# A change to a kernel

A Trainium2 kernel in raw Bass. Each change is traced through the code before it is run; then its result is given, and at the end why.

## The inputs

From the reference program:

~~~python
kernel_name = 'mk_gnn_preln_d1_gnn_r8_2806d4'
_drawn_inputs = setup_inputs
def setup_inputs(seed: int=0):
    np.random.seed(seed)
    _w = jnp.asarray
    def _rec_inputs():
        import jax
        import jax.numpy as jnp
        _gk = jax.random.key(seed)
        x = -0.000202 + 1 * jax.random.normal(jax.random.fold_in(_gk, 1), (12500, 64), jnp.float32)
        src = jax.random.randint(jax.random.fold_in(_gk, 2), (400000,), 0, 12500, jnp.int32)
        dst = jax.random.randint(jax.random.fold_in(_gk, 3), (400000,), 0, 12500, jnp.int32)
        _o = jnp.argsort(dst, stable=True)
        src = src[_o]
        dst = dst[_o]
        return (x, src, dst)
    x, src, dst = _rec_inputs()
    def _L0_gnn_setup():
        import jax, jax.numpy as jnp
        import numpy as np
        N_NODES = 12500
        N_EDGES = 200000
        IN_CH = 64
        OUT_CH = 64
        key = jax.random.key(seed)
        k1, k2, k3, k4 = jax.random.split(key, 4)
        x = jax.random.normal(k1, (N_NODES, IN_CH), dtype=jnp.float32)
        edge_index = jax.random.randint(k2, (2, N_EDGES), 0, N_NODES, dtype=jnp.int64)
        W1 = jax.random.normal(k3, (2 * IN_CH, OUT_CH), dtype=jnp.float32) * (1.0 / np.sqrt(2 * IN_CH))
        b1 = jnp.zeros((OUT_CH,), dtype=jnp.float32)
        W2 = jax.random.normal(k4, (OUT_CH, OUT_CH), dtype=jnp.float32) * (1.0 / np.sqrt(OUT_CH))
        b2 = jnp.zeros((OUT_CH,), dtype=jnp.float32)
        return {'x': x, 'edge_index': edge_index, 'W1': W1, 'b1': b1, 'W2': W2, 'b2': b2}
    _L0_gnn_all = _L0_gnn_setup()
    _L0_gnn_in = {k: v for k, v in _L0_gnn_all.items() if k in ('W1', 'b1', 'W2', 'b2')}
    del _L0_gnn_all
    return {'x': x, 'src': src, 'dst': dst, 'L0_gnn_W1': _L0_gnn_in['W1'], 'L0_gnn_b1': _L0_gnn_in['b1'], 'L0_gnn_W2': _L0_gnn_in['W2'], 'L0_gnn_b2': _L0_gnn_in['b2']}
def setup_inputs(seed=0):
    import zlib
    import numpy as np
    out = dict(_drawn_inputs(seed))
    spreads = {'L0_gnn_b1': (0.0, 0.1), 'L0_gnn_b2': (0.0, 0.1)}
    factors = {}
    for name, (base, spread) in spreads.items():
        noise = np.random.default_rng([zlib.crc32(name.encode()), seed]).standard_normal(out[name].shape)
        drawn = base * np.exp(spread * noise) if base else spread * noise
        out[name] = jnp.asarray(drawn.astype(out[name].dtype))
    for name, factor in factors.items():
        out[name] = (out[name] * factor).astype(out[name].dtype)
    return out
~~~

## The kernel

This version passes the check below. Parts that the changes do not touch are left out, as marked.

~~~python
from contextlib import ExitStack
import concourse.bass as bass
from concourse import mybir
F32 = mybir.dt.float32
BF16 = mybir.dt.bfloat16
FP16 = mybir.dt.float16
I32 = mybir.dt.int32
ALU = mybir.AluOpType
ACT = mybir.ActivationFunctionType
AX_X = mybir.AxisListType.X
FLT_MAX = 3.4028234663852886e38
EPS = 1e-5
P = 128
def edge_conv(nc, x, src, dst, W1, b1, W2, b2, out):
    N, C = x.shape
    E = src.shape[0]
    TILES = E // P
    CHUNK = 12
    RING = 18
    CHUNKS = TILES // CHUNK
    TAIL = TILES - CHUNKS * CHUNK
    assert E == P * TILES and 0 < TAIL <= 8 and TAIL % 2 == 1
    W = CHUNK * C
    GROUP = 8
    GROUPS = (CHUNK + GROUP - 1) // GROUP
    NP = 125
    NJ = N // NP
    SPARE = 96
    SPRAY = 112
    assert NP * NJ == N
    PIECES, PJ = 5, NJ // 5
    BLOCK = 160
    SAMPLES = E // BLOCK
    SCOLS = SAMPLES // NP
    SHALF = SCOLS // 2
    TO_WHOLE = 1.5 * (1 << 23)
    assert SCOLS * NP == SAMPLES
    BLK_RING = 28
    BATCH = 10
    SEARCHES = NJ + 1
    AE_RING = 2
    ZW = 2500
    ZEROS = TILES * C // ZW
    assert ZEROS * ZW == TILES * C
    ZQ = 4
    assert ZEROS % ZQ == 0
    OUT_OF_RANGE = float(1 << 22)
    OCTET = 8
    PAGES = -(-N // (OCTET * P))
    PARTS = 3
    QUARTER = 32
    assert N - (PAGES - 1) * OCTET * P <= OCTET * QUARTER and PARTS * QUARTER <= P
    KEYS_AHEAD, MATCH_AHEAD, PICK_AHEAD, CHOOSE_AHEAD = 5, 4, 3, 2
    FREE = 2
    PRESET_AT = 5
    PREFIX = 14
    FIRST_PICK = PICK_AHEAD
    def picks_in(c):
        return FIRST_PICK <= c < CHUNKS
    def pick_number(c):
        return c - FIRST_PICK
    def picks_below(c):
        return max(0, min(c, CHUNKS) - FIRST_PICK)
    def gathered_tiles(c):
        return (CHUNK - 1 if picks_in(c) else CHUNK) if c < CHUNKS else TAIL
    def gathered_count(c):
        return 16 * sum(gathered_tiles(d) for d in range(c % RING, c + 1, RING))
    BATCHED = 13
    BATCHES = -(-(CHUNKS + 1) // BATCHED)
    SRC_RING = 3
    SPLIT_AHEAD, FLAGS_AHEAD = KEYS_AHEAD + 2, 4
    MARKS = 2 * BATCHED
    assert CHUNKS % BATCHED == 0
    PAGES_FIRST = PAGES // 2 + 1
    with ExitStack() as ctx:
        def sb(name, shape, dt=F32):
            return ctx.enter_context(nc.sbuf_tensor(name, shape, dt))
        def psum(name, shape, dt=F32):
            return ctx.enter_context(nc.psum_tensor(name, shape, dt))
        def sem(name):
            return ctx.enter_context(nc.semaphore(name))
        a_table = nc.dram_tensor("a_table", [N, C], F32).ap()
        b_table = nc.dram_tensor("b_table", [N, C], F32).ap()
        a_edges = nc.dram_tensor("a_edges", [E, C], F32).ap()
        states = nc.dram_tensor("states", [E, C], F32).ap()
        rows = sb("rows", [P, RING, W])
        a_fill = sb("a_fill", [P, AE_RING, W])
        state = sb("state", [P, 2, W])
        zt = sb("zt", [P, GROUPS, 512])
        src_idx = sb("src_idx", [P, SRC_RING, BATCHED, CHUNK], I32)
        same = sb("same", [P, TILES])
        keep = sb("keep", [P, 2, 2, BATCHED * CHUNK])
        dst_all = sb("dst_all", [P, TILES + 1], I32)
        shared = sb("shared", [P, PAGES * PARTS * OCTET * C // 2])
# ... lines 95 to 99 left out
        a_rows = sb("a_rows", [P, NJ, C])
# ... lines 101 to 110 left out
        b2_rows = sb("b2_rows", [P, C])
        dst_rows = rows[:, 0:5, :].rearrange("p s w -> p (s w)").bitcast(I32)[:, 0:SCOLS * BLOCK]
        smp_i = dst_rows.rearrange("p (m k) -> p m k", k=BLOCK)[:, :, 0]
        smp = sb("smp", [P, 4, SCOLS])
# ... lines 115 to 120 left out
        column = marks[:, 2, :, 0:SEARCHES]
        ones_b = sb("ones_b", [P, SEARCHES], BF16)
        nid_i = sb("nid_i", [P, SEARCHES], I32)
        nid_half = sb("nid_half", [P, SEARCHES])
        blk = sb("blk", [P, SEARCHES])
        blk_idx = sb("blk_idx", [P, SEARCHES], I32)
        below = sb("below", [P, SEARCHES])
        first = sb("first", [P, SEARCHES])
        empty = sb("empty", [P, NJ])
        first_idx = sb("first_idx", [P, NJ], I32)
        last_idx = sb("last_idx", [P, NJ], I32)
        tmp_n = sb("tmp_n", [P, NJ])
        stat = sb("stat", [P, PIECES, 5, PJ])
        eps = sb("eps", [P, 1])
        lane = sb("lane", [P, 12])
        lane_i = sb("lane_i", [P, 2], I32)
        diag = sb("diag", [P, 2, P])
        caps = sb("caps", [C, 2, P])
        carry = sb("carry", [C, P])
        carry_cap = sb("carry_cap", [C, P])
        head = sb("head", [P, C])
        head_new = sb("head_new", [P, C])
        first_dst = sb("first_dst", [P, 1], I32)
        page_i = sb("page_i", [P, PAGES], I32)
# ... lines 145 to 158 left out
        ps_t = psum("ps_t", [P, GROUPS, 512])
        ps_m = psum("ps_m", [P, GROUPS, 512])
        ps_s = psum("ps_s", [P, 512])
        ps_g = psum("ps_g", [P, 2, 512])
        ps_x = psum("ps_x", [P, 512])
        ps_k = [ps_s[:, 0:P], ps_x[:, 0:P]]
        x_loaded = [sem(f"x_loaded{q}") for q in range(PIECES)]
        weights_loaded = sem("weights_loaded")
        w2_loaded = sem("w2_loaded")
        samples_loaded = sem("samples_loaded")
        dst_loaded = sem("dst_loaded")
        zero_row_set = sem("zero_row_set")
        zeros_stored = [sem(f"zeros_stored{s}") for s in range(ZQ)]
        w2_cleared = sem("w2_cleared")
        pool_const = sem("pool_const")
        pool_step = sem("pool_step")
        pool_ranks = sem("pool_ranks")
        dve_step = sem("dve_step")
        fill_step = sem("fill_step")
# ... lines 178 to 196 left out
        scatter_ready = sem("scatter_ready")
        a_scattered = sem("a_scattered")
# ... lines 199 to 212 left out
        relu_done = sem("relu_done")
        messages = sem("messages")
        state_stored = [sem(f"state_stored{s}") for s in range(2)]
        last_turned = sem("last_turned")
        carry_ready = sem("carry_ready")
        carry_turned = sem("carry_turned")
        head_loaded = sem("head_loaded")
        head_ready = sem("head_ready")
        head_stored = sem("head_stored")
        maxima_preset = sem("maxima_preset")
        maxima = [sem(f"maxima{g}") for g in range(NJ // BATCH)]
        x_again = sem("x_again")
        out_ready = sem("out_ready")
        out_stored = sem("out_stored")
        page_loaded = [sem(f"page_loaded{s}") for s in range(2)]
        page_part = sem("page_part")
        page_left = sem("page_left")
        table_ready = sem("table_ready")
        picks_set = sem("picks_set")
# ... lines 232 to 248 left out
        ROW_PARTS = ((0, SPRAY), (SPRAY, NP))
        def at(index, column):
            return bass.IndirectOffsetOnAxis(ap=index[:, column:column + 1], axis=0)
        def pairs(tiles):
            return [(k, min(2, tiles - k)) for k in range(0, tiles, 2)]
        def groups(tiles):
            return [(g, min(GROUP, tiles - g * GROUP)) for g in range((tiles + GROUP - 1) // GROUP)]
        block = ctx.enter_context(nc.Block())
        @block.sync
        def _(sp):
            for a, b in ROW_PARTS:
                sp.dma_start(dst_rows[a:b, :], dst.rearrange("(p k) -> p k", p=NP)[a:b, :]).then_inc(samples_loaded, 16)
            for q in range(PIECES):
                for a, b in ROW_PARTS:
                    sp.dma_start(xs[a:b, q * PJ:(q + 1) * PJ, :],
                                 x_nodes[a:b, q * PJ:(q + 1) * PJ, :]).then_inc(x_loaded[q], 16)
            def load_src(q):
                tiles = min(BATCHED * CHUNK, TILES - q * BATCHED * CHUNK)
                sp.dma_start(src_idx[:, q % SRC_RING, :, :].rearrange("p k t -> p (k t)")[:, 0:tiles],
                             src_lanes[:, q * BATCHED * CHUNK:q * BATCHED * CHUNK + tiles]
                             ).then_inc(src_loaded[q % SRC_RING], 16)
            for q in range(SRC_RING):
                load_src(q)
            sp.dma_start(dst_all[:, 1:], dst_lanes).then_inc(dst_loaded, 16)
            sp.wait_ge(zero_row_set, 1)
            for z in range(ZEROS):
                if z >= ZQ:
                    sp.wait_ge(zeros_stored[z % ZQ], 16 * (z // ZQ))
                sp.dma_start(a_lanes[:, z * ZW:(z + 1) * ZW], zero_rows).then_inc(zeros_stored[z % ZQ], 16)
            for s in range(ZQ):
                sp.wait_ge(zeros_stored[s], 16 * ZEROS // ZQ)
            sp.wait_ge(a_scattered, 16 * NJ)
            sp.wait_ge(page_part, PAGES * PARTS)
            for c in range(CHUNKS + 1):
                if c % BATCHED == 1 and SRC_RING <= c // BATCHED + 2 < BATCHES:
                    q = c // BATCHED + 2
                    over = (q - SRC_RING) * BATCHED + BATCHED - 1
                    sp.wait_ge(gathered[over % RING], gathered_count(over))
                    sp.wait_ge(keys_split, q - SRC_RING + 1)
                    load_src(q)
                tiles = CHUNK if c < CHUNKS else TAIL
                if c >= 1:
                    sp.wait_ge(fill_step, (c - 1) * CHUNK + 1)
                sp.dma_start(a_fill[:, c % AE_RING, 0:tiles * C],
                             a_lanes[:, c * W:c * W + tiles * C]).then_inc(a_loaded[c % AE_RING], 16)
            sp.wait_ge(picked, picks_below(CHUNKS) + FREE)
            sp.wait_ge(head_stored, 16)
            for a, b in ROW_PARTS:
                sp.dma_start(xs[a:b, :, :], x_nodes[a:b, :, :]).then_inc(x_again, 16)
            for g in range(NJ // BATCH):
                sp.wait_ge(out_ready, g + 1)
                for a, b in ROW_PARTS:
                    sp.dma_start(out_nodes[a:b, g * BATCH:(g + 1) * BATCH, :],
                                 a_rows[a:b, g * BATCH:(g + 1) * BATCH, :]).then_inc(out_stored, 16)
            sp.wait_ge(out_stored, 32 * (NJ // BATCH))
        @block.gpsimd
        def _(pool):
            nc.gpsimd.iota(rank_i[:, :], pattern=[[1, P + 1]], base=0, channel_multiplier=0).then_inc(pool_ranks, 1)
            nc.gpsimd.iota(page_i[:, :], pattern=[[P, PAGES]], base=0, channel_multiplier=1).then_inc(pool_ranks, 1)
            nc.gpsimd.iota(nid_i[0:NP, :], pattern=[[1, SEARCHES]], base=0, channel_multiplier=NJ).then_inc(pool_const, 1)
            nc.gpsimd.memset(ones[:, :], 1.0).then_inc(pool_step, 1)
            nc.gpsimd.memset(ident[:, :], 0.0).then_inc(pool_step, 1)
            nc.gpsimd.iota(lane_i[:, 0:1], pattern=[[0, 1]], base=-1, channel_multiplier=TILES).then_inc(pool_const, 1)
            pool.wait_ge(pool_step, 2)
            nc.gpsimd.affine_select(out=ident[:, :], in_=ident[:, :], compare_op=ALU.not_equal, fill=1.0, base=0,
                                    pattern=[[-1, P]], channel_multiplier=1).then_inc(pool_const, 1)
            for h in range(2):
                pool.dma_start(w1_raw[h * C:(h + 1) * C, :, :],
                               W1.rearrange("(h c) n -> c h n", h=2)).then_inc(weights_loaded, 16)
            pool.dma_start(b1_rows[0:NP, :], b1.rearrange("(o c) -> o c", o=1).to_broadcast((NP, C))
                           ).then_inc(weights_loaded, 16)
            pool.dma_start(b2_rows[0:NP, :], b2.rearrange("(o c) -> o c", o=1).to_broadcast((NP, C))
                           ).then_inc(weights_loaded, 16)
            pool.wait_ge(w2_cleared, 1)
            for h in range(2):
                pool.dma_start(w2_diag[h * C:(h + 1) * C, h, :], W2).then_inc(w2_loaded, 16)
            def gather_chunk(c, done=None):
                q, j = divmod(c, BATCHED)
                if j == 0:
                    pool.wait_ge(src_loaded[q % SRC_RING], (q // SRC_RING + 1) * 16)
                for t in range(gathered_tiles(c)):
                    nc.gpsimd.indirect_dma_start(
                        out=rows[:, c % RING, t * C:(t + 1) * C], out_offset=None,
                        in_=b_table, in_offset=at(src_idx[:, q % SRC_RING, j, :], t)).then_inc(done or gathered[c % RING], 16)
            def search(a, b):
                for j in range(a, min(b, SEARCHES)):
                    if j >= BLK_RING:
                        pool.wait_ge(blk_used, j - BLK_RING + 1)
                    nc.gpsimd.indirect_dma_start(
                        out=blocks[:, j % BLK_RING, :], out_offset=None,
                        in_=dst_blocks, in_offset=at(blk_idx, j)).then_inc(blk_loaded[j % BLK_RING], 16)
            pool.wait_ge(blk_ready, 1)
            search(0, SEARCHES)
            pool.wait_ge(b_stored, 32 * PIECES)
            for c in range(PREFIX):
                gather_chunk(c)
            pool.wait_ge(scatter_ready, 1)
            for s in range(ZQ):
                pool.wait_ge(zeros_stored[s], 16 * ZEROS // ZQ)
            last_edge = pool.to_reg(E - 1)
            def scatter_a(a, b):
                for j in range(a, b):
                    nc.gpsimd.indirect_dma_start(
                        out=a_edges, out_offset=at(first_idx, j), in_=a_rows[:, j, :], in_offset=None,
                        bounds_check=last_edge, oob_is_err=False).then_inc(a_scattered, 16)
            scatter_a(0, BATCH)
            pool.wait_ge(lane_idx_ready, 1)
            pool.wait_ge(a_stored, 32)
            nc.gpsimd.indirect_dma_start(
                out=a_fill[:, AE_RING - 1, W - C:W], out_offset=None,
                in_=a_table, in_offset=at(first_dst, 0)).then_inc(ends_gathered, 16)
            scatter_a(BATCH, NJ)
            for c in range(PREFIX, RING):
                gather_chunk(c)
            for c in range(RING, CHUNKS + 1):
                pool.wait_ge(z_turned, (c - RING + 1) * GROUPS)
                if c < CHUNKS:
                    gather_chunk(c)
                else:
                    gather_chunk(c, ends_gathered)
            pool.wait_ge(state_stored[0], 16 * (CHUNKS // 2 + 1))
            pool.wait_ge(state_stored[1], 16 * (CHUNKS // 2))
            nc.gpsimd.indirect_dma_start(
                out=head[:, :], out_offset=None, in_=states, in_offset=at(lane_i, 1)).then_inc(head_loaded, 16)
            pool.wait_ge(head_ready, 1)
            nc.gpsimd.indirect_dma_start(
                out=states, out_offset=at(lane_i, 1), in_=head_new[:, :], in_offset=None).then_inc(head_stored, 16)
            pool.wait_ge(head_stored, 16)
            pool.wait_ge(maxima_preset, 1)
            for j in range(NJ):
                nc.gpsimd.indirect_dma_start(
                    out=a_rows[:, j, :], out_offset=None, in_=states, in_offset=at(last_idx, j),
                    bounds_check=last_edge, oob_is_err=False).then_inc(maxima[j // BATCH], 16)
        @block.scalar
        def _(act):
            act.dma_start(dst_all[1:P, 0:1], dst_lanes[0:P - 1, TILES - 1:TILES],
                          allow_slow_non_contiguous=True).then_inc(dst_loaded, 16)
            counted = [0]
            def count_blocks(until):
                for j in range(counted[0], until):
                    act.wait_ge(blk_loaded[j % BLK_RING], 16 * (j // BLK_RING + 1))
                    if j >= 2:
                        act.wait_ge(blk_used, j - 1)
                    nc.scalar.activation(junk_act[0:NP, j % 2 * BLOCK:(j % 2 + 1) * BLOCK], blocks[0:NP, j % BLK_RING, :],
                                         ACT.Sign, scale=-1.0, bias=nid_half[0:NP, j:j + 1],
                                         accum_out=below[0:NP, j:j + 1]).then_inc(blk_used, 1)
                counted[0] = until
            def square(q):
                act.wait_ge(centred, q + 1)
                if q >= 1:
                    act.wait_ge(var_ready, q)
                nc.scalar.activation(squares[0:NP, :], xs[0:NP, q * PJ:(q + 1) * PJ, :].rearrange("p j c -> p (j c)"),
                                     ACT.Square).then_inc(squared, 1)
            def deviation(q):
                act.wait_ge(var_ready, q + 1)
                nc.scalar.activation(stat[0:NP, q, 3, :], stat[0:NP, q, 2, :], ACT.Sqrt, scale=1.0 / C,
                                     bias=eps[0:NP, :]).then_inc(sd_ready, 1)
# ... lines 406 to 429 left out
            def load_page(g):
                first_row = g * OCTET * P
                full = min(P, (N - first_row) // OCTET)
                part = b_table[first_row:first_row + full * OCTET, :].rearrange("(l e) c -> l (e c)", e=OCTET)
                rest = (N - first_row) % OCTET if full < P else 0
                for top in range(0, PARTS * QUARTER, QUARTER) if g == PAGES - 1 else (0,):
                    act.dma_start(page[top:top + full, g % 2, :], part).then_inc(page_loaded[g % 2], 16)
                    if rest:
                        act.dma_start(page[top + full:top + full + 1, g % 2, 0:rest * C],
                                      b_table[N - rest:N, :].rearrange("(o e) c -> o (e c)", o=1)
                                      ).then_inc(page_loaded[g % 2], 16)
# ... lines 441 to 444 left out
            for r, s in ROW_PARTS:
                act.dma_start(a_nodes[r:s, :, :], a_rows[r:s, :, :]).then_inc(a_stored, 16)
            act.wait_ge(b_stored, 32 * PIECES)
            act.wait_ge(page_left, 1)
# ... lines 449 to 455 left out
            def flags(q):
                tiles = min(BATCHED * CHUNK, TILES - q * BATCHED * CHUNK)
                now = same[:, q * BATCHED * CHUNK:q * BATCHED * CHUNK + tiles]
                nc.scalar.activation(keep[:, q % 2, 0, 0:tiles], now, ACT.Relu)
                nc.scalar.activation(keep[:, q % 2, 1, 0:tiles], now, ACT.Copy, scale=FLT_MAX).then_inc(keep_ready, 1)
            def spread_keys(c):
                n = pick_number(c)
                q, j = divmod(c, BATCHED)
                act.wait_ge(keys_split, q + 1)
                act.wait_ge(keys_turned, n - 1 + FREE)
                nc.scalar.activation(key_diag[:, n % 2, :], ident_h[:, :], ACT.Copy,
                                     scale=key_octet[:, q % 2, 0, j:j + 1]).then_inc(keys_spread, 1)
            def mask(c):
                n = pick_number(c)
                act.wait_ge(picked, n + 1 + FREE)
                act.wait_ge(octets_marked, c // BATCHED + 1)
                act.wait_ge(chosen, n + FREE)
                for o in range(OCTET):
                    last = nc.scalar.activation(masked[:, o, :], ps_g[:, n % 2, o * C:(o + 1) * C], ACT.Copy,
                                                scale=octet_is[:, c % MARKS, o:o + 1])
                last.then_inc(octet_masked, 1)
            def step(c, k, tiles=CHUNK):
                if (c + FLAGS_AHEAD) % BATCHED == 0 and c >= BATCHED - FLAGS_AHEAD:
                    flags((c + FLAGS_AHEAD) // BATCHED)
                if picks_in(c + KEYS_AHEAD):
                    spread_keys(c + KEYS_AHEAD)
                for g, n in groups(tiles):
                    act.wait_ge(z_turned, c * GROUPS + g + 1)
                    full = n // 2 * P
                    last = nc.scalar.activation(zt[:, g, 0:full], ps_t[:, g, 0:full], ACT.Relu)
                    if n % 2:
                        last = nc.scalar.activation(zt[0:C, g, full:full + P], ps_t[0:C, g, full:full + P], ACT.Relu)
                    last.then_inc(relu_done, 1)
                if picks_in(c + CHOOSE_AHEAD):
                    mask(c + CHOOSE_AHEAD)
                act.wait_ge(max_step, c * CHUNK + tiles + 1)
                act.dma_start(state_lanes[:, c * W:c * W + tiles * C], state[:, k % 2, 0:tiles * C]
                              ).then_inc(state_stored[k % 2], 16)
            for g in range(PAGES):
# ... lines 495 to 498 left out
                for t in range(PARTS):
                    if t >= 1:
                        act.wait_ge(page_left, 1 + g * (PARTS - 1) + t)
                    nc.scalar.activation(table[:, g, t, :], page[:, g % 2, :], ACT.Copy).then_inc(page_part, 1)
                if g + 2 < PAGES:
                    act.wait_ge(page_part, (g + 1) * PARTS)
                    load_page(g + 2)
            act.wait_ge(page_part, PAGES * PARTS)
            for t in range(1, PARTS):
                quarter = slice(t * QUARTER, (t + 1) * QUARTER)
                nc.scalar.activation(table[quarter, PAGES - 1, 0, :], table[quarter, PAGES - 1, t, :],
                                     ACT.Copy).then_inc(table_ready, 1)
            act.wait_ge(same_ready, 1)
            flags(0)
            act.sem_inc(octet_masked, FREE)
            act.sem_inc(keys_spread, FREE)
            for c in range(-KEYS_AHEAD, 0):
                if picks_in(c + KEYS_AHEAD):
                    spread_keys(c + KEYS_AHEAD)
            for c in range(CHUNKS):
                step(c, c)
                if c == PRESET_AT:
                    act.wait_ge(a_scattered, 16 * NJ)
                    nc.scalar.activation(a_rows[0:NP, :, :], b2_rows[0:NP, :].rearrange("p (o c) -> p o c", o=1)
                                         .to_broadcast((NP, NJ, C)), ACT.Copy, scale=-1.0).then_inc(maxima_preset, 1)
            step(CHUNKS, CHUNKS, TAIL)
            act.wait_ge(state_stored[0], 16 * (CHUNKS // 2 + 1))
            act.wait_ge(state_stored[1], 16 * (CHUNKS // 2))
        @block.tensor
        def _(pe):
            for m in range(SCOLS):
                if m % SHALF == 0:
                    pe.wait_ge(samples_marked, m // SHALF + 1)
                nc.tensor.matmul(ps_s[0:NP, 0:SEARCHES], above[0:NP, m, 0:NP], ones_b[0:NP, :], start=m == 0, stop=False)
                last = nc.tensor.matmul(ps_s[0:NP, 0:SEARCHES], inside[0:NP, m, 0:NP], column[0:NP, m, :],
# ... lines 534 to 536 left out
            def turn_h(g):
                if 4 * g % PJ == 0:
                    pe.wait_ge(centred, 4 * g // PJ + 1)
                if g >= 2:
                    pe.wait_ge(ht_ready, g - 1)
                for a in range(2):
                    last = nc.tensor.transpose(ps_t[:, g % 2, a * NP:(a + 1) * NP],
                                               xs[0:NP, 4 * g + 2 * a:4 * g + 2 * a + 2, :].rearrange("p j c -> p (j c)"),
                                               ident[0:NP, 0:NP])
                last.then_inc(ht_ps, 1)
            def products(g):
                pe.wait_ge(ht_ready, g + 1)
                if g >= 2:
                    pe.wait_ge(a_ready, g - 1)
                    pe.wait_ge(b_ready, g - 1)
                for a in range(2):
                    last = nc.tensor.matmul(ps_m[0:NP, g % 2, a * 2 * P:(a + 1) * 2 * P], ht[:, g % 2, a * NP:(a + 1) * NP],
                                            w1_diag[:, :, :, :].rearrange("p h w n -> p (h w n)"), start=True, stop=True)
                last.then_inc(ab_ps, 1)
# ... lines 556 to 570 left out
            def turn_keys(c):
                n = pick_number(c)
                pe.wait_ge(keys_spread, n + 1 + FREE)
                pe.wait_ge(keys_matched, n - 1 + FREE)
                nc.tensor.matmul(ps_k[n % 2], ones_h[:, :], key_diag[:, n % 2, :], start=True, stop=True).then_inc(keys_turned, 1)
            def pick(c, pages):
                n = pick_number(c)
                half = n % 2
                if pages[0] == 0:
                    pe.wait_ge(keys_matched, n + 1 + FREE)
                    pe.wait_ge(octet_masked, n - 1 + FREE)
                for g in pages:
                    for t in range(PARTS if g < PAGES - 1 else 1):
                        last = nc.tensor.matmul(ps_g[:, half, :], key_is[:, half, g, :], table[:, g, t, :],
                                                start=(g, t) == (0, 0), stop=g == PAGES - 1)
                if pages[-1] == PAGES - 1:
                    last.then_inc(picked, 1)
            def step(c, k, tiles=CHUNK):
                for g, n in groups(tiles):
                    pe.wait_ge(z_ready, c * GROUPS + g + 1)
                    for a, m in pairs(n):
                        t = g * GROUP + a
                        last = nc.tensor.transpose(ps_t[0:m * C, g, a * C:a * C + P],
                                                   rows[:, k % RING, t * C:(t + m) * C], ident[:, :])
                    last.then_inc(z_turned, 1)
                if picks_in(c + PICK_AHEAD):
                    pick(c + PICK_AHEAD, range(PAGES_FIRST))
                for g, n in groups(tiles):
                    pe.wait_ge(relu_done, c * GROUPS + g + 1)
                    for a, m in pairs(n):
                        last = nc.tensor.matmul(ps_m[:, g, a * C:(a + m) * C], zt[0:m * C, g, a * C:a * C + P],
                                                w2_pair[0:m * C, 0:m * C], start=True, stop=True)
                    last.then_inc(messages, 1)
                if picks_in(c + KEYS_AHEAD):
                    turn_keys(c + KEYS_AHEAD)
                if picks_in(c + PICK_AHEAD):
                    pick(c + PICK_AHEAD, range(PAGES_FIRST, PAGES))
# ... lines 608 to 616 left out
            step(CHUNKS, CHUNKS, TAIL)
            pe.wait_ge(max_step, CHUNKS * CHUNK + TAIL + 1)
            nc.tensor.transpose(ps_s[0:C, P:2 * P], state[:, 0, (TAIL - 1) * C:TAIL * C], ident[:, :]).then_inc(last_turned, 1)
            pe.wait_ge(carry_ready, 1)
            nc.tensor.transpose(ps_s[:, 2 * P:2 * P + C], carry_cap[:, :], ident[0:C, 0:C]).then_inc(carry_turned, 1)
        @block.vector
        def _(dve):
            steps = [0]
            def link(instruction):
                steps[0] += 1
                instruction.then_inc(dve_step, 1)
                dve.wait_ge(dve_step, steps[0])
            nc.vector.memset(w2_diag[:, :, :], 0.0).then_inc(w2_cleared, 1)
            nc.vector.memset(zero_rows, 0.0).then_inc(zero_row_set, 1)
            nc.vector.memset(blk_idx[:, :], 0)
            nc.vector.memset(ones_b[:, :], 1.0)
            dve.wait_ge(pool_ranks, 2)
            link(nc.vector.tensor_copy(rank[:, :], rank_i[:, :]))
            dve.wait_ge(samples_loaded, 32)
            link(nc.vector.tensor_copy(smp[0:NP, 0, :], smp_i[0:NP, :]))
            link(nc.vector.tensor_scalar(smp[0:NP, 1, :], smp[0:NP, 0, :], 1.0 / NJ, 0.5 / NJ - 0.5, ALU.mult, ALU.add))
            link(nc.vector.tensor_scalar(smp[0:NP, 1, :], smp[0:NP, 1, :], TO_WHOLE, None, ALU.add))
            link(nc.vector.tensor_scalar(smp[0:NP, 2, :], smp[0:NP, 1, :], -TO_WHOLE, None, ALU.add))
            link(nc.vector.scalar_tensor_tensor(smp[0:NP, 3, :], smp[0:NP, 2, :], -float(NJ), smp[0:NP, 0, :],
                                                ALU.mult, ALU.add))
            def nodes(values, n):
                return values[0:NP, 0:n].rearrange("p (o n) -> p o n", o=1).to_broadcast((NP, SHALF, n))
            def samples(k, h, n):
                return smp[0:NP, k, h * SHALF:(h + 1) * SHALF].rearrange("p (m o) -> p m o", o=1).to_broadcast((NP, SHALF, n))
            for h in range(2):
                now = slice(h * SHALF, (h + 1) * SHALF)
                nc.vector.tensor_tensor(inside[0:NP, now, 0:NP], nodes(rank, NP), samples(2, h, NP), ALU.is_equal)
                nc.vector.tensor_tensor(above[0:NP, now, 0:NP], nodes(rank, NP), samples(2, h, NP), ALU.is_gt)
                nc.vector.tensor_tensor(column[0:NP, now, :], nodes(rank, SEARCHES), samples(3, h, SEARCHES),
                                        ALU.is_gt).then_inc(samples_marked, 1)
            nc.vector.memset(eps[:, :], EPS)
            nc.vector.memset(first_idx[:, :], int(OUT_OF_RANGE))
            nc.vector.memset(last_idx[:, :], int(OUT_OF_RANGE))
            nc.vector.memset(dst_all[0:1, 0:1], -1)
            nc.vector.memset(ones_h[:, :], 1.0)
            link(nc.vector.memset(w1_diag[:, :, :, :], 0.0))
            dve.wait_ge(pool_const, 3)
            nc.vector.tensor_scalar(nid_half[0:NP, :], nid_i[0:NP, :], -0.5, None, ALU.add).then_inc(consts_set, 1)
            dve.wait_ge(samples_counted, 1)
            link(nc.vector.tensor_scalar(blk[0:NP, :], ps_s[0:NP, 0:SEARCHES], -1.0, 0.0, ALU.add, ALU.max))
            nc.vector.tensor_copy(blk_idx[0:NP, :], blk[0:NP, :]).then_inc(blk_ready, 1)
            nc.vector.memset(page[:, :, :], 0.0).then_inc(page_left, 1)
            def piece(q):
                return xs[0:NP, q * PJ:(q + 1) * PJ, :]
            def spread(values):
                return values.rearrange("p (j o) -> p j o", o=1).to_broadcast((NP, PJ, C))
            def centre(q):
                dve.wait_ge(x_loaded[q], 32)
                s = stat[0:NP, q, :, :]
                link(nc.vector.tensor_reduce(s[:, 0, :], piece(q), AX_X, ALU.add))
                link(nc.vector.tensor_scalar(s[:, 1, :], s[:, 0, :], 1.0 / C, None, ALU.mult))
                nc.vector.tensor_tensor(piece(q), piece(q), spread(s[:, 1, :]), ALU.subtract).then_inc(centred, 1)
            def variance(q):
                dve.wait_ge(squared, q + 1)
                nc.vector.tensor_reduce(stat[0:NP, q, 2, :], squares[0:NP, :].rearrange("p (j c) -> p j c", c=C),
                                        AX_X, ALU.add).then_inc(var_ready, 1)
            for q in range(PIECES + 1):
                if q < PIECES:
                    centre(q)
                if q >= 1:
                    variance(q - 1)
            dve.wait_ge(weights_loaded, 64)
            for h in range(2):
                half = slice(h * C, (h + 1) * C)
                nc.vector.tensor_tensor(w1_diag[half, h, 0, :], w1_raw[half, 0, :], w1_raw[half, 1, :],
                                        ALU.subtract).then_inc(w1_ready, 1)
                nc.vector.tensor_copy(w1_diag[half, h, 1, :], w1_raw[half, 1, :]).then_inc(w1_ready, 1)
            nc.vector.memset(a_rows[SPARE:, :, :], 0.0)
            dve.wait_ge(sd_ready, PIECES)
            link(nc.vector.reciprocal(stat[0:NP, :, 4, :], stat[0:NP, :, 3, :]))
            def lanes():
                dve.wait_ge(dst_loaded, 32)
                nc.vector.tensor_copy(first_dst[:, :], dst_all[:, 1:2])
                nc.vector.tensor_scalar(lane[:, 0:1], dst_all[:, 1:2], 0.5, None, ALU.add).then_inc(lane_idx_ready, 1)
                link(nc.vector.tensor_tensor(same[:, 0:TILES], dst_all[:, 1:], dst_all[:, 0:TILES], ALU.is_equal))
                link(nc.vector.tensor_tensor(lane[:, 2:3], dst_all[:, 1:2], dst_all[:, TILES:TILES + 1], ALU.is_equal))
                link(nc.vector.tensor_tensor(lane[:, 3:4], lane[:, 2:3], same[:, 0:1], ALU.mult))
                dve.wait_ge(pool_const, 3)
                nc.vector.tensor_scalar(diag[:, 0, :], ident[:, :], same[:, 0:1], None, ALU.mult)
                nc.vector.tensor_scalar(diag[:, 1, :], ident[:, :], lane[:, 3:4], None, ALU.mult).then_inc(diag_ready, 1)
                dve.wait_ge(diag_ready, 1)
                nc.vector.tensor_scalar(same[:, 0:TILES], same[:, 0:TILES], 2.0, -1.0, ALU.mult, ALU.add).then_inc(same_ready, 1)
                dve.wait_ge(caps_ps, 1)
                link(nc.vector.tensor_scalar(caps[:, :, :].rearrange("p f q -> p (f q)"), ps_s[0:C, 0:2 * P],
# ... lines 706 to 710 left out
                    last = nc.vector.scalar_tensor_tensor(a_rows[0:NP, j, :], ps_m[0:NP, g % 2, j % 4 * 2 * C:(j % 4 * 2 + 1) * C],
                                                          stat[0:NP, j // PJ, 4, j % PJ:j % PJ + 1], b1_rows[0:NP, :],
                                                          ALU.mult, ALU.add)
                last.then_inc(a_ready, 1)
            lanes()
            dve.wait_ge(blk_used, SEARCHES)
            link(nc.vector.tensor_scalar(below[0:NP, :], below[0:NP, :], 0.5, BLOCK / 2.0, ALU.mult, ALU.add))
            link(nc.vector.scalar_tensor_tensor(first[0:NP, :], blk[0:NP, :], float(BLOCK), below[0:NP, :], ALU.mult, ALU.add))
            link(nc.vector.tensor_tensor(empty[0:NP, :], first[0:NP, 0:NJ], first[0:NP, 1:SEARCHES], ALU.is_equal))
            nc.vector.scalar_tensor_tensor(first_idx[0:NP, :], empty[0:NP, :], OUT_OF_RANGE, first[0:NP, 0:NJ],
                                           ALU.mult, ALU.add).then_inc(scatter_ready, 1)
            link(nc.vector.tensor_scalar(tmp_n[0:NP, :], first[0:NP, 1:SEARCHES], -1.0, 0.0, ALU.add, ALU.max))
            nc.vector.scalar_tensor_tensor(last_idx[0:NP, :], empty[0:NP, :], OUT_OF_RANGE, tmp_n[0:NP, :],
                                           ALU.mult, ALU.add)
            dve.wait_ge(first_count, 1)
            link(nc.vector.tensor_scalar(lane[:, 4:5], lane[:, 1:2], float(TILES), 0.5, ALU.add, ALU.mult))
            link(nc.vector.tensor_copy(lane[:, 5:6], lane_i[:, 0:1]))
            nc.vector.tensor_tensor(lane_i[:, 1:2], lane[:, 4:5], lane[:, 5:6], ALU.add).then_inc(caps_ready, 1)
            nc.vector.tensor_copy(ident_h[:, :], ident[:, :])
            link(nc.vector.tensor_copy(page_keys[:, :], page_i[:, :]))
            for t in range(1, PARTS):
                quarter = page_keys[t * QUARTER:(t + 1) * QUARTER, PAGES - 1:PAGES]
                nc.vector.tensor_scalar(quarter, quarter, -float(t * QUARTER), None, ALU.add)
            nc.vector.tensor_copy(octets[:, :], rank[:, 0:OCTET]).then_inc(picks_set, 1)
            for g in range(PAGES):
                for t in range(PARTS - 1):
                    dve.wait_ge(page_part, g * PARTS + t + 1)
                    nc.vector.tensor_tensor(page[:, g % 2, :], page[:, g % 2, :], table[:, g, t, :],
                                            ALU.subtract).then_inc(page_left, 1)
            dve.wait_ge(picks_set, 1)
            dve.sem_inc(max_step, 1)
            dve.sem_inc(keys_matched, FREE)
            dve.sem_inc(chosen, FREE)
            def tiles_of(c):
                return CHUNK if c < CHUNKS else TAIL
            def flag(c, kind, t):
                q, j = divmod(c, BATCHED)
                return keep[:, q % 2, kind, j * CHUNK + t:j * CHUNK + t + 1]
            def fill_ready(c):
                dve.wait_ge(a_loaded[c % AE_RING], (c // AE_RING + 1) * 16)
                dve.wait_ge(keep_ready, c // BATCHED + 1)
            def fill(c, t):
                slot = c % AE_RING
                if t == 0:
                    before = a_fill[:, 1 - slot, W - C:W]
                else:
                    before = a_fill[:, slot, (t - 1) * C:t * C]
                if c * CHUNK + t > 0:
                    dve.wait_ge(fill_step, c * CHUNK + t)
                here = a_fill[:, slot, t * C:(t + 1) * C]
                nc.vector.scalar_tensor_tensor(here, before, flag(c, 0, t), here,
                                               ALU.mult, ALU.add).then_inc(fill_step, 1)
            def add(c):
                dve.wait_ge(fill_step, c * CHUNK + tiles_of(c))
                if c < CHUNKS:
                    dve.wait_ge(gathered[c % RING], gathered_count(c))
                    if picks_in(c):
                        dve.wait_ge(chosen, pick_number(c) + 1 + FREE)
                else:
                    dve.wait_ge(ends_gathered, 16 + 16 * TAIL)
                for g, n in groups(tiles_of(c)):
                    part = slice(g * GROUP * C, (g * GROUP + n) * C)
                    nc.vector.tensor_tensor(rows[:, c % RING, part], rows[:, c % RING, part],
                                            a_fill[:, c % AE_RING, part], ALU.add).then_inc(z_ready, 1)
            def maximum(c, t):
                half = c % 2
# ... lines 777 to 781 left out
                else:
                    before = state[:, half, (t - 1) * C:t * C]
                dve.wait_ge(max_step, c * CHUNK + t + 1)
                nc.vector.scalar_tensor_tensor(state[:, half, t * C:(t + 1) * C], before,
                                               flag(c, 1, t), ps_m[:, g, r * C:(r + 1) * C],
# ... lines 787 to 804 left out
            def match_keys(c):
                n = pick_number(c)
                half = n % 2
                dve.wait_ge(keys_turned, n + 1 + FREE)
                dve.wait_ge(picked, n - 1 + FREE)
                nc.vector.tensor_tensor(
                    key_is[:, half, :, :],
                    ps_k[half].rearrange("p (o e) -> p o e", o=1).to_broadcast((P, PAGES, P)),
                    page_keys[:, :].rearrange("p (g o) -> p g o", o=1).to_broadcast((P, PAGES, P)),
                    ALU.is_equal).then_inc(keys_matched, 1)
            def choose(c):
                dve.wait_ge(octet_masked, pick_number(c) + 1 + FREE)
                nc.vector.tensor_reduce(rows[:, c % RING, W - C:W], masked[:, :, :].rearrange("p o c -> p c o"),
                                        AX_X, ALU.add).then_inc(chosen, 1)
            split_keys(0)
            for c in range(MATCH_AHEAD):
                if picks_in(c):
                    match_keys(c)
            LEAD = 2
            def fill_all(c):
                fill_ready(c)
                for t in range(CHUNK):
                    fill(c, t)
# ... lines 828 to 861 left out
            dve.wait_ge(carry_turned, 1)
            dve.wait_ge(head_loaded, 16)
            nc.vector.tensor_tensor(head_new[:, :], head[:, :], ps_s[:, 2 * P:2 * P + C], ALU.max).then_inc(head_ready, 1)
            dve.wait_ge(x_again, 32)
# ... lines 866 to 871 left out
_INS = ["x", "src", "dst", "L0_gnn_W1", "L0_gnn_b1", "L0_gnn_W2", "L0_gnn_b2"]
def kernel(**inputs):
# ... lines 874 to 879 left out
    for name in _INS:
        a = _np.ascontiguousarray(inputs[name])
        arrays[f"in_{name}_dram"] = a
        args.append(nc.dram_tensor(f"in_{name}_dram", a.shape, _mybir.dt.from_np(a.dtype), kind="ExternalInput").ap())
    shape = arrays["in_x_dram"].shape
    args.append(nc.dram_tensor("out_dram", shape, _mybir.dt.float32, kind="ExternalOutput").ap())
# ... lines 886 to 889 left out
~~~

## The check

Each version is built for the chip and then run in the instruction-level simulator with its race detector on. The run must end, and the outputs must be finite and agree with the reference within bounds. A version can fail by a data race, a semaphore race, a deadlock, NaN or inf, wrong values, a read of memory that it has not written, or a refusal by the build. The simulator fills memory that was never written with NaN and refuses most reads of bytes that still belong to an earlier tile. The race detector takes semaphore waits and drains, with what follows from them, as order. Queue order serves between TensorE's matmuls and transposes, except in the row-tile case below; on another engine it does not order a compute instruction's write after an earlier compute instruction's read, whatever the distance. It also counts as data races, when nothing orders them, two engines on one PSUM bank and 32-partition quadrant, reads included; two matmuls from different row tiles of one tiling mode into one bank and quadrant; and two Pool instructions in which different Q7 cores both read or both write the same 16 partitions, the cores being counted from each operand's start partition. A wait on an engine's compute instruction covers its earlier compute instructions. Most reads of SBUF or PSUM bytes last written under another tensor's name are refused, padding included.

## Change 1, to the kernel above

~~~diff
--- before.py
+++ after.py
@@ -15,8 +15,8 @@
     N, C = x.shape
     E = src.shape[0]
     TILES = E // P
-    CHUNK = 12
-    RING = 18
+    CHUNK = 10
+    RING = 21
     CHUNKS = TILES // CHUNK
     TAIL = TILES - CHUNKS * CHUNK
     assert E == P * TILES and 0 < TAIL <= 8 and TAIL % 2 == 1
@@ -44,7 +44,7 @@
     assert ZEROS * ZW == TILES * C
     ZQ = 4
     assert ZEROS % ZQ == 0
-    OUT_OF_RANGE = float(1 << 22)
+    assert E + P * NJ < 1 << 24
     OCTET = 8
     PAGES = -(-N // (OCTET * P))
     PARTS = 3
@@ -53,7 +53,7 @@
     KEYS_AHEAD, MATCH_AHEAD, PICK_AHEAD, CHOOSE_AHEAD = 5, 4, 3, 2
     FREE = 2
     PRESET_AT = 5
-    PREFIX = 14
+    PREFIX = 17
     FIRST_PICK = PICK_AHEAD
     def picks_in(c):
         return FIRST_PICK <= c < CHUNKS
@@ -81,8 +81,9 @@
             return ctx.enter_context(nc.semaphore(name))
         a_table = nc.dram_tensor("a_table", [N, C], F32).ap()
         b_table = nc.dram_tensor("b_table", [N, C], F32).ap()
-        a_edges = nc.dram_tensor("a_edges", [E, C], F32).ap()
-        states = nc.dram_tensor("states", [E, C], F32).ap()
+        edge_rows = nc.dram_tensor("a_edges", [E + P * NJ, C], F32).ap()
+        state_rows = nc.dram_tensor("states", [E + 1, C], F32).ap()
+        a_edges, states = edge_rows[0:E, :], state_rows[0:E, :]
         rows = sb("rows", [P, RING, W])
         a_fill = sb("a_fill", [P, AE_RING, W])
         state = sb("state", [P, 2, W])
@@ -127,11 +128,15 @@
         below = sb("below", [P, SEARCHES])
         first = sb("first", [P, SEARCHES])
         empty = sb("empty", [P, NJ])
+        away = sb("away", [P, NJ])
         first_idx = sb("first_idx", [P, NJ], I32)
         last_idx = sb("last_idx", [P, NJ], I32)
         tmp_n = sb("tmp_n", [P, NJ])
         stat = sb("stat", [P, PIECES, 5, PJ])
         eps = sb("eps", [P, 1])
+        no_edge = sb("no_edge", [1, C])
+        spare_i = sb("spare_i", [P, NJ], I32)
+        spare = sb("spare", [P, NJ])
         lane = sb("lane", [P, 12])
         lane_i = sb("lane_i", [P, 2], I32)
         diag = sb("diag", [P, 2, P])
@@ -165,7 +170,7 @@
         x_loaded = [sem(f"x_loaded{q}") for q in range(PIECES)]
         weights_loaded = sem("weights_loaded")
         w2_loaded = sem("w2_loaded")
-        samples_loaded = sem("samples_loaded")
+        samples_loaded = [sem(f"samples_loaded{h}") for h in range(2)]
         dst_loaded = sem("dst_loaded")
         zero_row_set = sem("zero_row_set")
         zeros_stored = [sem(f"zeros_stored{s}") for s in range(ZQ)]
@@ -219,7 +224,9 @@
         head_loaded = sem("head_loaded")
         head_ready = sem("head_ready")
         head_stored = sem("head_stored")
-        maxima_preset = sem("maxima_preset")
+        no_edge_row = sem("no_edge_row")
+        no_edge_set = sem("no_edge_set")
+        spare_set = sem("spare_set")
         maxima = [sem(f"maxima{g}") for g in range(NJ // BATCH)]
         x_again = sem("x_again")
         out_ready = sem("out_ready")
@@ -256,8 +263,10 @@
         block = ctx.enter_context(nc.Block())
         @block.sync
         def _(sp):
-            for a, b in ROW_PARTS:
-                sp.dma_start(dst_rows[a:b, :], dst.rearrange("(p k) -> p k", p=NP)[a:b, :]).then_inc(samples_loaded, 16)
+            for h in range(2):
+                now = slice(h * SHALF * BLOCK, (h + 1) * SHALF * BLOCK)
+                for a, b in ROW_PARTS:
+                    sp.dma_start(dst_rows[a:b, now], dst.rearrange("(p k) -> p k", p=NP)[a:b, now]).then_inc(samples_loaded[h], 16)
             for q in range(PIECES):
                 for a, b in ROW_PARTS:
                     sp.dma_start(xs[a:b, q * PJ:(q + 1) * PJ, :],
@@ -309,6 +318,8 @@
             nc.gpsimd.memset(ones[:, :], 1.0).then_inc(pool_step, 1)
             nc.gpsimd.memset(ident[:, :], 0.0).then_inc(pool_step, 1)
             nc.gpsimd.iota(lane_i[:, 0:1], pattern=[[0, 1]], base=-1, channel_multiplier=TILES).then_inc(pool_const, 1)
+            nc.gpsimd.iota(first_idx[:, :], pattern=[[1, NJ]], base=E, channel_multiplier=NJ).then_inc(spare_set, 1)
+            nc.gpsimd.iota(spare_i[:, :], pattern=[[1, NJ]], base=E, channel_multiplier=NJ).then_inc(spare_set, 1)
             pool.wait_ge(pool_step, 2)
             nc.gpsimd.affine_select(out=ident[:, :], in_=ident[:, :], compare_op=ALU.not_equal, fill=1.0, base=0,
                                     pattern=[[-1, P]], channel_multiplier=1).then_inc(pool_const, 1)
@@ -345,12 +356,10 @@
             pool.wait_ge(scatter_ready, 1)
             for s in range(ZQ):
                 pool.wait_ge(zeros_stored[s], 16 * ZEROS // ZQ)
-            last_edge = pool.to_reg(E - 1)
             def scatter_a(a, b):
                 for j in range(a, b):
                     nc.gpsimd.indirect_dma_start(
-                        out=a_edges, out_offset=at(first_idx, j), in_=a_rows[:, j, :], in_offset=None,
-                        bounds_check=last_edge, oob_is_err=False).then_inc(a_scattered, 16)
+                        out=edge_rows, out_offset=at(first_idx, j), in_=a_rows[:, j, :], in_offset=None).then_inc(a_scattered, 16)
             scatter_a(0, BATCH)
             pool.wait_ge(lane_idx_ready, 1)
             pool.wait_ge(a_stored, 32)
@@ -369,16 +378,16 @@
             pool.wait_ge(state_stored[0], 16 * (CHUNKS // 2 + 1))
             pool.wait_ge(state_stored[1], 16 * (CHUNKS // 2))
             nc.gpsimd.indirect_dma_start(
-                out=head[:, :], out_offset=None, in_=states, in_offset=at(lane_i, 1)).then_inc(head_loaded, 16)
+                out=head[:, :], out_offset=None, in_=state_rows, in_offset=at(lane_i, 1)).then_inc(head_loaded, 16)
             pool.wait_ge(head_ready, 1)
             nc.gpsimd.indirect_dma_start(
-                out=states, out_offset=at(lane_i, 1), in_=head_new[:, :], in_offset=None).then_inc(head_stored, 16)
+                out=state_rows, out_offset=at(lane_i, 1), in_=head_new[:, :], in_offset=None).then_inc(head_stored, 16)
             pool.wait_ge(head_stored, 16)
-            pool.wait_ge(maxima_preset, 1)
+            pool.wait_ge(a_scattered, 16 * NJ)
+            pool.wait_ge(no_edge_set, 16)
             for j in range(NJ):
                 nc.gpsimd.indirect_dma_start(
-                    out=a_rows[:, j, :], out_offset=None, in_=states, in_offset=at(last_idx, j),
-                    bounds_check=last_edge, oob_is_err=False).then_inc(maxima[j // BATCH], 16)
+                    out=a_rows[:, j, :], out_offset=None, in_=state_rows, in_offset=at(last_idx, j)).then_inc(maxima[j // BATCH], 16)
         @block.scalar
         def _(act):
             act.dma_start(dst_all[1:P, 0:1], dst_lanes[0:P - 1, TILES - 1:TILES],
@@ -518,9 +527,10 @@
             for c in range(CHUNKS):
                 step(c, c)
                 if c == PRESET_AT:
-                    act.wait_ge(a_scattered, 16 * NJ)
-                    nc.scalar.activation(a_rows[0:NP, :, :], b2_rows[0:NP, :].rearrange("p (o c) -> p o c", o=1)
-                                         .to_broadcast((NP, NJ, C)), ACT.Copy, scale=-1.0).then_inc(maxima_preset, 1)
+                    act.wait_ge(weights_loaded, 64)
+                    nc.scalar.activation(no_edge[:, :], b2_rows[0:1, :], ACT.Copy, scale=-1.0).then_inc(no_edge_row, 1)
+                    act.wait_ge(no_edge_row, 1)
+                    act.dma_start(state_rows[E:E + 1, :], no_edge[:, :]).then_inc(no_edge_set, 16)
             step(CHUNKS, CHUNKS, TAIL)
             act.wait_ge(state_stored[0], 16 * (CHUNKS // 2 + 1))
             act.wait_ge(state_stored[1], 16 * (CHUNKS // 2))
@@ -632,26 +642,27 @@
             nc.vector.memset(ones_b[:, :], 1.0)
             dve.wait_ge(pool_ranks, 2)
             link(nc.vector.tensor_copy(rank[:, :], rank_i[:, :]))
-            dve.wait_ge(samples_loaded, 32)
-            link(nc.vector.tensor_copy(smp[0:NP, 0, :], smp_i[0:NP, :]))
-            link(nc.vector.tensor_scalar(smp[0:NP, 1, :], smp[0:NP, 0, :], 1.0 / NJ, 0.5 / NJ - 0.5, ALU.mult, ALU.add))
-            link(nc.vector.tensor_scalar(smp[0:NP, 1, :], smp[0:NP, 1, :], TO_WHOLE, None, ALU.add))
-            link(nc.vector.tensor_scalar(smp[0:NP, 2, :], smp[0:NP, 1, :], -TO_WHOLE, None, ALU.add))
-            link(nc.vector.scalar_tensor_tensor(smp[0:NP, 3, :], smp[0:NP, 2, :], -float(NJ), smp[0:NP, 0, :],
-                                                ALU.mult, ALU.add))
             def nodes(values, n):
                 return values[0:NP, 0:n].rearrange("p (o n) -> p o n", o=1).to_broadcast((NP, SHALF, n))
             def samples(k, h, n):
                 return smp[0:NP, k, h * SHALF:(h + 1) * SHALF].rearrange("p (m o) -> p m o", o=1).to_broadcast((NP, SHALF, n))
             for h in range(2):
                 now = slice(h * SHALF, (h + 1) * SHALF)
+                dve.wait_ge(samples_loaded[h], 32)
+                link(nc.vector.tensor_copy(smp[0:NP, 0, now], smp_i[0:NP, now]))
+                link(nc.vector.tensor_scalar(smp[0:NP, 1, now], smp[0:NP, 0, now], 1.0 / NJ, 0.5 / NJ - 0.5, ALU.mult, ALU.add))
+                link(nc.vector.tensor_scalar(smp[0:NP, 1, now], smp[0:NP, 1, now], TO_WHOLE, None, ALU.add))
+                link(nc.vector.tensor_scalar(smp[0:NP, 2, now], smp[0:NP, 1, now], -TO_WHOLE, None, ALU.add))
+                link(nc.vector.scalar_tensor_tensor(smp[0:NP, 3, now], smp[0:NP, 2, now], -float(NJ), smp[0:NP, 0, now],
+                                                    ALU.mult, ALU.add))
                 nc.vector.tensor_tensor(inside[0:NP, now, 0:NP], nodes(rank, NP), samples(2, h, NP), ALU.is_equal)
                 nc.vector.tensor_tensor(above[0:NP, now, 0:NP], nodes(rank, NP), samples(2, h, NP), ALU.is_gt)
                 nc.vector.tensor_tensor(column[0:NP, now, :], nodes(rank, SEARCHES), samples(3, h, SEARCHES),
                                         ALU.is_gt).then_inc(samples_marked, 1)
             nc.vector.memset(eps[:, :], EPS)
-            nc.vector.memset(first_idx[:, :], int(OUT_OF_RANGE))
-            nc.vector.memset(last_idx[:, :], int(OUT_OF_RANGE))
+            nc.vector.memset(last_idx[:, :], E)
+            dve.wait_ge(spare_set, 2)
+            nc.vector.tensor_copy(spare[:, :], spare_i[:, :])
             nc.vector.memset(dst_all[0:1, 0:1], -1)
             nc.vector.memset(ones_h[:, :], 1.0)
             link(nc.vector.memset(w1_diag[:, :, :, :], 0.0))
@@ -717,11 +728,14 @@
             link(nc.vector.tensor_scalar(below[0:NP, :], below[0:NP, :], 0.5, BLOCK / 2.0, ALU.mult, ALU.add))
             link(nc.vector.scalar_tensor_tensor(first[0:NP, :], blk[0:NP, :], float(BLOCK), below[0:NP, :], ALU.mult, ALU.add))
             link(nc.vector.tensor_tensor(empty[0:NP, :], first[0:NP, 0:NJ], first[0:NP, 1:SEARCHES], ALU.is_equal))
-            nc.vector.scalar_tensor_tensor(first_idx[0:NP, :], empty[0:NP, :], OUT_OF_RANGE, first[0:NP, 0:NJ],
-                                           ALU.mult, ALU.add).then_inc(scatter_ready, 1)
+            link(nc.vector.tensor_tensor(away[0:NP, :], spare[0:NP, :], first[0:NP, 0:NJ], ALU.subtract))
+            link(nc.vector.tensor_tensor(away[0:NP, :], away[0:NP, :], empty[0:NP, :], ALU.mult))
+            nc.vector.tensor_tensor(first_idx[0:NP, :], away[0:NP, :], first[0:NP, 0:NJ], ALU.add).then_inc(scatter_ready, 1)
+            dve.wait_ge(scatter_ready, 1)
             link(nc.vector.tensor_scalar(tmp_n[0:NP, :], first[0:NP, 1:SEARCHES], -1.0, 0.0, ALU.add, ALU.max))
-            nc.vector.scalar_tensor_tensor(last_idx[0:NP, :], empty[0:NP, :], OUT_OF_RANGE, tmp_n[0:NP, :],
-                                           ALU.mult, ALU.add)
+            link(nc.vector.tensor_scalar(away[0:NP, :], tmp_n[0:NP, :], -1.0, float(E), ALU.mult, ALU.add))
+            link(nc.vector.tensor_tensor(away[0:NP, :], away[0:NP, :], empty[0:NP, :], ALU.mult))
+            nc.vector.tensor_tensor(last_idx[0:NP, :], away[0:NP, :], tmp_n[0:NP, :], ALU.add)
             dve.wait_ge(first_count, 1)
             link(nc.vector.tensor_scalar(lane[:, 4:5], lane[:, 1:2], float(TILES), 0.5, ALU.add, ALU.mult))
             link(nc.vector.tensor_copy(lane[:, 5:6], lane_i[:, 0:1]))
~~~

### Trace

1. Hunks in order.
   - `CHUNK` 12→10, `RING` 18→21. This touches `rows`, `a_fill`, `state`, `src_idx`, `keep` and every per-chunk count.
   - `OUT_OF_RANGE` goes, and an assert on `E + P * NJ` arrives.
   - `PREFIX` 14→17.
   - DRAM `a_edges` grows by P*NJ rows as `edge_rows`, and `states` by one row as `state_rows`. The old names become slices.
   - New SBUF: `away`, `no_edge`, `spare_i`, `spare`.
   - `samples_loaded` becomes two semaphores. `maxima_preset` goes; `no_edge_row`, `no_edge_set` and `spare_set` arrive.
   - The SP sample load is split into halves.
   - Pool gets two iotas. The scatter and the final gather lose their `bounds_check` argument. The final gather waits on `a_scattered` and `no_edge_set`.
   - ACT writes one row to DRAM instead of presetting `a_rows`.
   - DVE forms samples by halves and computes `first_idx`/`last_idx` through `away`.

2. Constants. E = 400000 and TILES = 3125. CHUNKS = 312 and TAIL = 5, odd and at most 8. 312 = 24*13, so `assert CHUNKS % BATCHED == 0` holds and BATCHES = 25. CHUNKS is even as 260 was, so the tail uses `state` half 0 and `a_fill` slot 0. `state_stored[0]` ends at 16*157 and `[1]` at 16*156, as waited. E + 12800 = 412800 is below 2^24.

3. Do the views on `rows` still fit? W = 640. `dst_rows` takes five slots, 3200 words, and SCOLS*BLOCK = 20*160 = 3200: an exact fit. The definitions of `zero_rows`, `xs`, `blocks` and `squares` are left out. Slots 17..20 hold 2560 words against ZW = 2500, and Pool gathers into them only after the `zeros_stored` waits. `state` holds 1280 words, the size of `squares`. The numbers agree with views of these sizes, but the unseen lines stay a residual risk. `rows` falls from 55296 to 53760 bytes and `a_fill` and `state` shrink by 1024 each, against 1456 bytes of new tensors, so space falls.

4. Groups at CHUNK = 10. `groups(10)` gives (0,8) and (1,2). For g = 1, PE transposes `rows[:, slot, 512:640]` into `ps_t[0:128, 1, 0:128]`. ACT relus `full` = 128 columns and the odd branch is skipped. The product goes to `ps_m[:, 1, 0:128]`. GROUPS stays 2, so chunk c ends `z_turned`, `relu_done` and `z_ready` at 2(c+1). The tail has only g = 0, value 625. In a picked chunk nine tiles are gathered and `choose` fills `W - C:W`, tile 9. Every column read is written.

5. Ring trips. Pool gathers chunks 0..16, then 17..20. Chunk 21 waits `z_turned` ≥ 2, which is chunk 0 turned. `gathered[0]` needs 160 for chunk 0 and 160+144 = 304 for chunk 21. Can a later gather on one semaphore fill an earlier count? Chunk c+21 is issued only after chunk c is turned, which follows its `gathered` wait. It cannot. The tail, c = 312, waits 2*292 and increments `ends_gathered`: 16 + 80 = 96, the waited total.

6. Can `load_src` deadlock with a longer ring? For q = 3, SP loads at c = 14 after `gathered[12]` = 144 and `keys_split` ≥ 1. Pool needs it at chunk 39, where chunks through 38 are already issued. In general SP loads at 13q-25 while Pool stands at 13q, and chunk 13q-25 depends on gathers already made. For the last, q = 24, SP loads at c = 287 and Pool uses it at 312. Progress holds.

7. Sample halves. SP posts two DMAs of 16 on `samples_loaded[h]`, and DVE waits 32, the full total. `now` is 0:1600 words for h = 0, which is samples 0..9. `smp_i[0:NP, now]` reads word 160*9 = 1440 at most, and h = 1 starts at word 1600. Each `smp` step is linked. PE at m = 0 waits `samples_marked` 1 and at m = 10 waits 2. DVE's second half writes disjoint columns, so no overlap with PE.

8. Who writes `first_idx` before the scatter? Pool's iota writes all 128 partitions: 400000 + 100p + j, at most 412799, within `edge_rows`. DVE waits `spare_set` 2 and overwrites 0:NP much later. Pool waits `scatter_ready`, which covers both. The rows for partitions 125..127 come from the memset of `a_rows[SPARE:]`. Empty nodes get (spare - first) + first = spare, exact in fp32; others get `first`. Every target is unique, as the Trainium skill's DMA page requires for an indirect scatter.

9. Reuse of `away`. The first two writes are linked. `first_idx` reads it and increments `scatter_ready`, and `dve.wait_ge(scatter_ready, 1)` closes the overwrite below. The second pair is linked too. For an empty node, E - tmp + tmp = 400000, the extra row. `spare` has no link of its own, but the linked `w1_diag` memset after it covers it, and the `last_idx` memset as well. The final `last_idx` write is covered by the next linked lane operation, ahead of `caps_ready` and the DVE increments that lead to `head_ready`.

10. The removed preset carried ACT's wait on `a_scattered`. Does the gather still overwrite `a_rows` safely? Pool now has `pool.wait_ge(a_scattered, 16 * NJ)` before it, and waited `a_stored` 32 much earlier, so both readers are done. Every lane and column is written by the gather, as every index is in range.

11. The extra state row. ACT waits `weights_loaded` 64 (four DMAs), so `b2_rows[0:1]` is present. It writes `no_edge`, waits its own `no_edge_row`, then stores. Pool waits `no_edge_set` 16 before the final gather. Row E thus holds -b2, the value the preset gave an empty node.

12. The head gather and scatter use `state_rows` before Pool waits on `no_edge_set`. Do they touch row E? `lane_i[:, 1]` is p*3125 - 1 plus the count of the lane's opening run, at most 399999; row E is not named. A detector that took the whole tensor for an indirect access would object, but it would equally object to the 100 mutually unordered scatters into `a_edges` in the passing version. The access is therefore judged by the rows named, and the store to row E is disjoint.

13. New operands. The iotas write SBUF int32 from Pool. The activation is SBUF to SBUF on one partition. The [1, 64] store goes from ACT. Whether an iota base of 400000 is limited, the Trainium skill does not say. Semaphores grow by six by count of names (three more `gathered`, assuming one per slot), against the 256 on the core, of which some are reserved. Lines in `maximum`, `split_keys` and `lanes` are partly left out.

14. No fault is found. The riskiest new access is the scatter and final gather without `bounds_check`: it is closed by indices at most 412799 and 400000, and by the `a_scattered` and `no_edge_set` waits. What remains is unseen views on `rows` with a smaller W. The forecast is that the version passes.

Verdict before the run: it passes the check (chance of passing: 83 in 100).

### Result

The version passed the check. It also gave the right result on a Trainium2 chip.

## Why change 1 passed

A near version failed with a data race:

~~~text
RaceCondition: Single-core race (core 0)
WRITE(a_edges) without proper synchronization with prior op WRITE(a_edges) that updates a_scattered to 16, but this WRITE only waited on a_scattered >= 0. Both are SDMA packets (numbered per (queue, engine) ring, over the whole run, in the order their producers registered them): prior is packet #263 on SWDGE queue 0 (qPoolDynamic) engine 15; current is packet #264 on SWDGE queue 0 (qPoolDynamic) engine 15: same ring (engine 15), but no packet from #263 up to (not including) #264 carries DMB or WB, and a bit on the later packet itself orders nothing before it. Remedy: DMB or WB on the earlier p [cut]
[cut]
~~~

From that version to this one (the hunks that bear on the fault; one other is left out):

~~~diff
--- before.py
+++ after.py
@@ -82,5 +82,5 @@
         a_table = nc.dram_tensor("a_table", [N, C], F32).ap()
         b_table = nc.dram_tensor("b_table", [N, C], F32).ap()
-        edge_rows = nc.dram_tensor("a_edges", [E + P, C], F32).ap()
+        edge_rows = nc.dram_tensor("a_edges", [E + P * NJ, C], F32).ap()
         state_rows = nc.dram_tensor("states", [E + 1, C], F32).ap()
         a_edges, states = edge_rows[0:E, :], state_rows[0:E, :]
@@ -136,6 +136,6 @@
         eps = sb("eps", [P, 1])
         no_edge = sb("no_edge", [1, C])
-        spare_i = sb("spare_i", [P, 1], I32)
-        spare = sb("spare", [P, 1])
+        spare_i = sb("spare_i", [P, NJ], I32)
+        spare = sb("spare", [P, NJ])
         lane = sb("lane", [P, 12])
         lane_i = sb("lane_i", [P, 2], I32)
@@ -319,6 +319,6 @@
             nc.gpsimd.memset(ident[:, :], 0.0).then_inc(pool_step, 1)
             nc.gpsimd.iota(lane_i[:, 0:1], pattern=[[0, 1]], base=-1, channel_multiplier=TILES).then_inc(pool_const, 1)
-            nc.gpsimd.iota(first_idx[:, :], pattern=[[0, NJ]], base=E, channel_multiplier=1).then_inc(spare_set, 1)
-            nc.gpsimd.iota(spare_i[:, :], pattern=[[0, 1]], base=E, channel_multiplier=1).then_inc(spare_set, 1)
+            nc.gpsimd.iota(first_idx[:, :], pattern=[[1, NJ]], base=E, channel_multiplier=NJ).then_inc(spare_set, 1)
+            nc.gpsimd.iota(spare_i[:, :], pattern=[[1, NJ]], base=E, channel_multiplier=NJ).then_inc(spare_set, 1)
             pool.wait_ge(pool_step, 2)
             nc.gpsimd.affine_select(out=ident[:, :], in_=ident[:, :], compare_op=ALU.not_equal, fill=1.0, base=0,
@@ -729,5 +729,5 @@
             link(nc.vector.scalar_tensor_tensor(first[0:NP, :], blk[0:NP, :], float(BLOCK), below[0:NP, :], ALU.mult, ALU.add))
             link(nc.vector.tensor_tensor(empty[0:NP, :], first[0:NP, 0:NJ], first[0:NP, 1:SEARCHES], ALU.is_equal))
-            link(nc.vector.tensor_scalar(away[0:NP, :], first[0:NP, 0:NJ], -1.0, spare[0:NP, :], ALU.mult, ALU.add))
+            link(nc.vector.tensor_tensor(away[0:NP, :], spare[0:NP, :], first[0:NP, 0:NJ], ALU.subtract))
             link(nc.vector.tensor_tensor(away[0:NP, :], away[0:NP, :], empty[0:NP, :], ALU.mult))
             nc.vector.tensor_tensor(first_idx[0:NP, :], away[0:NP, :], first[0:NP, 0:NJ], ALU.add).then_inc(scatter_ready, 1)
~~~

The easiest place to break is the scatter without `bounds_check`. Pool issues NJ = 100 scatters with no wait on `a_scattered` between them, so their target rows must differ across DMAs.

DVE rewrites `first_idx` only on `0:NP`, so lanes 125 to 127 keep the iota's value. `pattern=[[1, NJ]], base=E, channel_multiplier=NJ` gives E + 100p + j: distinct for every lane and column, at most 412799, inside `[E + P * NJ, C]`. `spare` holds the same numbers for empty nodes.

The near version's `pattern=[[0, NJ]]` with `channel_multiplier=1` gave E + p in every column. Each padding lane then wrote one row in all 100 scatters. The message reports WRITE(a_edges) against WRITE(a_edges), the later having waited only `a_scattered >= 0`, with no barrier between the packets. The colliding rows are likely those of lanes 125 to 127; the message does not name the lanes.

The rule is in the message. The Trainium skill's DMA page agrees: DMAs are unordered even on one engine and queue. The original kernel dropped such rows through `bounds_check=last_edge`. In the near version the padding lanes carry zeros, and no printed line reads rows of `edge_rows` from E up, so harm on a chip looks unlikely there (not run).

The trace in hindsight. The forecast was right. Step 8 decided it: targets up to 412799, "Every target is unique". Its support is too narrow, though. The rule it cites concerns repeats within one DMA, and the near version's E + p was also unique within each DMA. Step 12 notes the "100 mutually unordered scatters" but does not join this to the padding lanes, and step 14 credits bounds and waits rather than distinctness.

Steps 3 and 13 rested partly on left-out lines, and step 12 on a guess about the detector. The result settles those doubts for the simulator: the smaller-W views, the iota base, the semaphore count, and the head access beside the row E store. The chip gave the right result too.

To carry over. When dropped out-of-bounds scatter rows are redirected to spare rows, check that targets are distinct across all scatters in flight, not only within each one. Include the padding lanes that keep the initial index.
